# A change to a kernel

A Trainium2 kernel in raw Bass. Each change is traced through the code before it is run; then its result is given, and at the end why.

## The inputs

The reference program's inputs, by name, type and shape:

~~~text
x: float32 [8, 1024, 512]
ctx_1024: float32 [8, 1024, 512]
mask_Bx1x1xS2_bf1: bool [8, 1, 1, 1024]
L0_xattn_Wq: float32 [512, 512]
L0_xattn_Wk: float32 [512, 512]
L0_xattn_Wv: float32 [512, 512]
L0_xattn_Wo: float32 [512, 512]
L0_ffn_W_r: float32 [512, 512]
L0_ffn_W_k: float32 [512, 512]
L0_ffn_W_v: float32 [512, 512]
L0_ffn_mu_r: float32 [512]
L0_ffn_mu_k: float32 [512]
~~~

## The kernel

This version passes the check below. Parts that the changes do not touch are left out, as marked.

~~~python
from contextlib import ExitStack
import concourse.bass as bass
from concourse import mybir
from concourse.alu_op_type import AluOpType as ALU
F32 = mybir.dt.float32
F32R = mybir.dt.float32r
U8 = mybir.dt.uint8
ACT = mybir.ActivationFunctionType
B, L, D = 8, 1024, 512
H, DH = 16, 32
P = 128
C = D // P
BLK = 512
NB = L // BLK
TT = BLK // P
HG = P // DH
G = H // HG
QT = L // P
KC = L // P
NG = B * G
STACK = 3 * DH + 1
EPS = 1e-5
SCALE = float(1.0 / DH ** 0.5)
MASKED = float(2.0 ** 120)
def products(nc, out, stat, mov):
    n = 0
    for c in range(C):
        for s, m in ((1, 0), (0, 1), (0, 0)):
            last = nc.tensor.matmul(out, stat(s, c), mov(m, c), start=n == 0, stop=n == 3 * C - 1)
            n += 1
    return last
def make_identity(nc, ident, made):
    nc.gpsimd.memset(ident[:], 0.0).then_inc(made, 1)
    nc.gpsimd.wait_ge(made, 1)
    nc.gpsimd.affine_select(out=ident[:], in_=ident[:], compare_op=ALU.not_equal, fill=1.0, base=0,
                            pattern=[[-1, P]], channel_multiplier=1).then_inc(made, 1)
def prepare_weights(nc, tag, weights, halves, ident, identity_made, first, mask=None, mask_rows=None):
    with ExitStack() as ctx:
        nat = [ctx.enter_context(nc.sbuf_tensor(f"{tag}_nat{k}", [P, C, D], F32)) for k in range(len(weights))]
        banks = [ctx.enter_context(nc.psum_tensor(f"{tag}_bank{k}", [P, D], F32)) for k in range(4)]
        loaded = [ctx.enter_context(nc.semaphore(f"{tag}_loaded{k}")) for k in range(len(weights))]
        transposed = ctx.enter_context(nc.semaphore(f"{tag}_transposed"))
        high_made = ctx.enter_context(nc.semaphore(f"{tag}_high"))
        low_made = ctx.enter_context(nc.semaphore(f"{tag}_low"))
        if mask is not None:
            mask_in = ctx.enter_context(nc.sbuf_tensor("mask_in", [B, L], U8))
            mask_row = ctx.enter_context(nc.sbuf_tensor("mask_row", [B, L], F32R))
            mask_loaded = ctx.enter_context(nc.semaphore("mask_loaded"))
            mask_made = ctx.enter_context(nc.semaphore("mask_made"))
            mask_stored = ctx.enter_context(nc.semaphore("mask_stored"))
        block = ctx.enter_context(nc.Block())
        @block.sync
        def _(sp):
            for k, w in enumerate(weights):
                sp.dma_start(nat[k][:], w.rearrange("(o p) c -> p o c", p=P)).then_inc(loaded[k], 16)
            if mask is not None:
                sp.dma_start(mask_in[:], mask.rearrange("b x y k -> (b x y) k")).then_inc(mask_loaded, 16)
                sp.wait_ge(mask_made, 1)
                for g in range(G):
                    sp.dma_start(mask_rows.rearrange("(b g) k -> g b k", g=G)[g],
                                 mask_row[:].bitcast(F32)).then_inc(mask_stored, 16)
                sp.wait_ge(mask_stored, 16 * G)
        @block.gpsimd
        def _(pool):
            if first:
                make_identity(nc, ident, identity_made)
        @block.tensor
        def _(pe):
            pe.wait_ge(identity_made, 2)
            for k in range(len(weights)):
                pe.wait_ge(loaded[k], 16)
                for c in range(C):
                    n = k * C + c
                    if n >= 4:
                        pe.wait_ge(low_made, n - 3)
                    for o in range(C):
                        last = nc.tensor.transpose(banks[n % 4][:, o * P:(o + 1) * P],
                                                   nat[k][:, o, c * P:(c + 1) * P], ident[:])
                    last.then_inc(transposed, 1)
        @block.scalar
        def _(act):
            for k in range(len(weights)):
                for c in range(C):
                    n = k * C + c
                    act.wait_ge(transposed, n + 1)
                    nc.scalar.activation(halves[k][0][:, c, :], banks[n % 4][:], ACT.Copy).then_inc(high_made, 1)
        @block.vector
        def _(dve):
            for k in range(len(weights)):
                for c in range(C):
                    n = k * C + c
                    dve.wait_ge(high_made, n + 1)
                    nc.vector.tensor_tensor(halves[k][1][:, c, :], banks[n % 4][:],
                                            halves[k][0][:, c, :].bitcast(F32), ALU.subtract).then_inc(low_made, 1)
            if mask is not None:
                dve.wait_ge(mask_loaded, 16)
                nc.vector.tensor_scalar(mask_row[:], mask_in[:], MASKED, -MASKED, ALU.mult, ALU.add).then_inc(mask_made, 1)
def project(nc, x, ctx_in, wq, wk, wv, ident, q_half, k_half, v_rows, q_scale=SCALE):
    with ExitStack() as ctx:
        def sb(name, shape, dt=F32):
            return ctx.enter_context(nc.sbuf_tensor("a_" + name, shape, dt))
        def sem(name):
            return ctx.enter_context(nc.semaphore("a_" + name))
# ... lines 104 to 115 left out
        t_bank = [ctx.enter_context(nc.psum_tensor(f"a_t{k}", [P, BLK], F32)) for k in range(2)]
        p_bank = [ctx.enter_context(nc.psum_tensor(f"a_p{k}", [P, BLK], F32)) for k in range(6)]
        x_loaded = [sem(f"x_loaded{j}") for j in range(NB)]
        c_loaded = [sem(f"c_loaded{j}") for j in range(NB)]
        PB = 3 * C
# ... lines 121 to 139 left out
        def _(sp):
            def load_x(i, j):
                sp.dma_start(x_in[j][:], x[i, j * BLK:(j + 1) * BLK, :].rearrange("(t p) c -> p t c", p=P)
                             ).then_inc(x_loaded[j], 16)
            def load_c(i, j):
                sp.dma_start(c_in[j][:], ctx_in[i, j * BLK:(j + 1) * BLK, :].rearrange("(t p) c -> p t c", p=P)
                             ).then_inc(c_loaded[j], 16)
            def store(i, j):
                n = NB * i + j
                for first, out, half, stored in ((0, q_out, q_half, q_stored), (C, k_out, k_half, k_stored)):
                    sp.wait_ge(bank_free, n * PB + (6 + first + C))
                    for s in range(2):
                        sp.dma_start(half[s][i, :, :, j * BLK:(j + 1) * BLK], out[s][:].bitcast(F32)
                                     ).then_inc(stored, 16)
                sp.wait_ge(bank_free, n * PB + (6 + PB))
                for g in range(G):
                    sp.dma_start(v_rows[i, g, :, j * TT:(j + 1) * TT, :], v_out[:, :, g * P:(g + 1) * P]
                                 ).then_inc(v_stored, 16)
            for j in range(NB):
                load_x(0, j)
                load_c(0, j)
            with sp.Fori(0, B - 1) as i:
                for j in range(NB):
                    sp.wait_ge(c_turned, (NB * i + j) * C + C)
                    load_c(i + 1, j)
                    sp.wait_ge(x_turned, (NB * i + j) * C + C)
                    load_x(i + 1, j)
                    store(i, j)
            for j in range(NB):
                store(B - 1, j)
            sp.wait_ge(q_stored, 32 * (NB * B + 1))
            sp.wait_ge(k_stored, 32 * (NB * B + 1))
            sp.wait_ge(v_stored, 16 * G * (NB * B + 1))
        @block.tensor
        def _(pe):
            def turn(src, i, j, before, turned):
                for c in range(C):
                    pe.wait_ge(t_free, (NB * i + j) * 2 * C + (before + c + 1))
                    for tt in range(TT):
                        last = nc.tensor.transpose(t_bank[c % 2][:, tt * P:(tt + 1) * P],
                                                   src[:, tt, c * P:(c + 1) * P], ident[:])
                    last.then_inc(turned, 1)
            def turn_x(i, j):
                pe.wait_ge(normalised, (NB * i + j) + 1)
                turn(x_in[j], i, j, 0, x_turned)
            def turn_c(i, j):
                pe.wait_ge(c_loaded[j], i * 16 + 16)
                turn(c_in[j], i, j, C, c_turned)
            def stage(i, j, ahead):
                n = NB * i + j
                turn_c(i, j)
                for first, w, src in ((0, wq, xT), (C, wk, cT)):
                    pe.wait_ge(t_free, n * 2 * C + (2 + C + first))
                    for o in range(C):
                        pe.wait_ge(bank_free, n * PB + (first + o + 1))
                        products(nc, p_bank[(first + o) % 6][:], lambda s, c: w[s][:, c, o * P:(o + 1) * P],
                                 lambda s, c: src[s][:, c, :]).then_inc(projected, 1)
                if ahead:
                    turn_x(*ahead)
                for tt in range(TT):
                    pe.wait_ge(bank_free, n * PB + (2 * C + tt + 1))
                    products(nc, p_bank[(2 * C + tt) % 6][:], lambda s, c: cT[s][:, c, tt * P:(tt + 1) * P],
                             lambda s, c: wv[s][:, c, :]).then_inc(projected, 1)
            turn_x(0, 0)
            with pe.Fori(0, B - 1) as i:
                stage(i, 0, (i, 1))
                stage(i, 1, (i + 1, 0))
            stage(B - 1, 0, (B - 1, 1))
            stage(B - 1, 1, None)
        @block.gpsimd
        def _(pool):
            nc.gpsimd.memset(power[:], -0.5).then_inc(power_made, 1)
            pool.wait_ge(power_made, 1)
            with pool.Fori(0, NB * B) as n:
                pool.wait_ge(variance_made, n + 1)
                nc.gpsimd.tensor_tensor(rstd[:], variance[:], power[:], ALU.pow).then_inc(rstd_made, 1)
        @block.scalar
        def _(act):
            act.sem_inc(q_stored, 32)
            act.sem_inc(k_stored, 32)
            def split_high(i, j, dst, turned):
                for c in range(C):
                    act.wait_ge(turned, (NB * i + j) * C + (c + 1))
                    nc.scalar.activation(dst[:, c, :], t_bank[c % 2][:], ACT.Copy).then_inc(turned_high, 1)
            def stage(i, j, ahead):
                n = NB * i + j
                split_high(i, j, cT[0], c_turned)
                for out, stored, first, scale in ((q_out, q_stored, 0, SCALE), (k_out, k_stored, C, 1.0)):
                    act.wait_ge(stored, n * 32 + 32)
                    for o in range(C):
                        act.wait_ge(projected, n * PB + (first + o + 1))
                        nc.scalar.activation(out[0][:, o, :], p_bank[(first + o) % 6][:], ACT.Copy, scale=scale
                                             ).then_inc(out_high, 1)
                if ahead:
                    split_high(*ahead, xT[0], x_turned)
            split_high(0, 0, xT[0], x_turned)
            with act.Fori(0, B - 1) as i:
                stage(i, 0, (i, 1))
                stage(i, 1, (i + 1, 0))
            stage(B - 1, 0, (B - 1, 1))
            stage(B - 1, 1, None)
        @block.vector
        def _(dve):
            dve.sem_inc(t_free, 2)
            dve.sem_inc(bank_free, 6)
            dve.sem_inc(v_stored, 16 * G)
            def moments_of(i, j):
                n = NB * i + j
                dve.wait_ge(x_loaded[j], i * 16 + 16)
                for tt in range(TT):
                    last = nc.vector.bn_stats(stats[:, tt, :], x_in[j][:, tt, :])
                last.then_inc(stats_made, 1)
                dve.wait_ge(stats_made, n + 1)
                dve.sem_inc(stats_seen, 1)
                for tt in range(TT):
                    last = nc.vector.bn_aggr(moments[:, tt, :], stats[:, tt, :])
                last.then_inc(moments_made, 1)
                dve.wait_ge(moments_made, n + 1)
                nc.vector.tensor_scalar(variance[:], moments[:, :, 1], EPS, None, ALU.add).then_inc(variance_made, 1)
            def normalise(i, j):
                dve.wait_ge(rstd_made, (NB * i + j) + 1)
                for tt in range(TT):
                    last = nc.vector.tensor_scalar(x_in[j][:, tt, :], x_in[j][:, tt, :], moments[:, tt, 0:1],
                                                   rstd[:, tt:tt + 1], ALU.subtract, ALU.mult)
                last.then_inc(normalised, 1)
            def split_low(i, j, before, dst):
                for c in range(C):
                    dve.wait_ge(turned_high, (NB * i + j) * 2 * C + (before + c + 1))
                    nc.vector.tensor_tensor(dst[1][:, c, :], t_bank[c % 2][:], dst[0][:, c, :].bitcast(F32),
                                            ALU.subtract).then_inc(t_free, 1)
            def stage(i, j, ahead):
                n = NB * i + j
                split_low(i, j, C, cT)
                if ahead:
                    moments_of(*ahead)
                for out, first, scale in ((q_out, 0, SCALE), (k_out, C, 1.0)):
                    for o in range(C):
                        dve.wait_ge(out_high, n * 2 * C + (first + o + 1))
                        nc.vector.scalar_tensor_tensor(out[1][:, o, :], p_bank[(first + o) % 6][:], scale,
                                                       out[0][:, o, :].bitcast(F32), ALU.mult, ALU.subtract
                                                       ).then_inc(bank_free, 1)
                    if ahead and first == 0:
                        normalise(*ahead)
                if ahead:
                    split_low(*ahead, 0, xT)
                dve.wait_ge(v_stored, n * (16 * G) + 16 * G)
                for tt in range(TT):
                    dve.wait_ge(projected, n * PB + (2 * C + tt + 1))
                    nc.vector.tensor_copy(v_out[:, tt, :], p_bank[(2 * C + tt) % 6][:]).then_inc(bank_free, 1)
            moments_of(0, 0)
            normalise(0, 0)
            split_low(0, 0, 0, xT)
            with dve.Fori(0, B - 1) as i:
                stage(i, 0, (i, 1))
                stage(i, 1, (i + 1, 0))
            stage(B - 1, 0, (B - 1, 1))
            stage(B - 1, 1, None)
def attend(nc, q_half, k_half, v_rows, mask_rows, inverse_rows, ident, attended):
    with ExitStack() as ctx:
        def sb(name, shape, dt=F32):
            return ctx.enter_context(nc.sbuf_tensor("b_" + name, shape, dt))
        def sem(name):
            return ctx.enter_context(nc.semaphore("b_" + name))
        U = KC * HG
        TILES = HG * QT
        M0, M1, TURN = 2, 27, 28
        SUMS, INVERT, DIVIDE = 4, 12, TURN
        PARTS = 4
        RING = 4
        ADDED = 6
        A = HG * (ADDED - 1)
        W = HG * L // P
        q_stack = [sb(f"q_stack{p}", [STACK + 2, HG, L], F32R) for p in range(2)]
        k_stack = [sb(f"k_stack{p}", [STACK + 2, HG, L], F32R) for p in range(2)]
        v_in = [sb(f"v_in{p}", [P, KC, P]) for p in range(2)]
        prob = [sb(f"prob{k}", [P, HG, L]) for k in range(RING)]
        acc = [sb(f"acc{p}", [P, HG, L]) for p in range(2)]
        neg_max = sb("neg_max", [P, TILES])
        max_half = [sb(f"max_half{s}", [TILES, P], F32R) for s in range(2)]
        ones_block = sb("ones_block", [P, DH])
        sums = sb("sums", [P, L])
        sums_in = sb("sums_in", [P, W])
        inverse = sb("inverse", [P, W])
        inverse_wide = sb("inverse_wide", [P, L])
        raw = sb("raw", [P, L])
        result = [sb(f"result{p}", [P, L]) for p in range(2)]
        m_bank = [ctx.enter_context(nc.psum_tensor(f"b_m{k}", [P, L], F32)) for k in range(2)]
        score = [ctx.enter_context(nc.psum_tensor(f"b_score{k}", [P, BLK], F32)) for k in range(2)]
        out_bank = ctx.enter_context(nc.psum_tensor("b_out", [P, L], F32))
# ... lines 329 to 349 left out
        block = ctx.enter_context(nc.Block())
        def uses(first, last):
            found = []
            for u in range(U):
                if not last and M0 <= u < M1:
                    found += [(u, "tile", n) for n in range(TILES * (u - M0) // (M1 - M0), TILES * (u - M0 + 1) // (M1 - M0))]
                if not first and u in (SUMS, SUMS + 1):
                    found.append((u, "sums", u - SUMS))
                if not last and u == TURN:
                    found.append((u, "turn", 0))
            return found
        START = [(0, "tile", n) for n in range(TILES)] + [(0, "turn", 0)]
        FIRST, MIDDLE, LAST, END = uses(True, False), uses(False, False), uses(False, True), [
            (0, "sums", 0), (0, "sums", 1)]
        def used(g, plan):
            if plan is START:
                return 0
            if plan is FIRST:
                return len(START)
            before = len(START) + len(FIRST) - len(MIDDLE)
            return g * len(MIDDLE) + (before + (len(LAST) - len(MIDDLE) if plan is END else 0))
        def slot(p, plan, n):
            g = 2 - p if plan is MIDDLE else NG - 1 if plan is LAST else NG if plan is END else 0
            return (used(g, plan) + n) % 2
        def read(g, plan, kind):
            return used(g, plan) + (2 + max(n for n, use in enumerate(plan) if use[1] == kind) + 1)
        def filled(g, plan, kind):
            return read(g, plan, kind) - 2
        def groups(eng, group):
            group(0, 0, FIRST)
            with eng.Fori(0, NG // 2 - 1) as i:
                group(i * 2 + 1, 1, MIDDLE)
                group(i * 2 + 2, 0, MIDDLE)
            group(NG - 1, 1, LAST)
        LOADS = 7
        @block.sync
        def _(sp):
            def load_head(g, p, h):
                done = head_loaded[p][h]
                for stack, half, order in ((q_stack, q_half, (0, 0, 1)), (k_stack, k_half, (0, 1, 0))):
                    for r, s in enumerate(order):
                        sp.dma_start(stack[p][r * DH:(r + 1) * DH, h, :].bitcast(F32), half[s][g, h * DH:(h + 1) * DH, :]
                                     ).then_inc(done, 16)
                sp.dma_start(k_stack[p][STACK - 1:STACK, h, :].bitcast(F32), mask_rows[g].rearrange("(a k) -> a k", a=1)
                             ).then_inc(done, 16)
            def load_v(g, p):
                sp.dma_start(v_in[p][:], v_rows[g]).then_inc(v_loaded[p], 16)
            def set_maxima(g, p, plan):
                sp.wait_ge(m_free, read(g if plan is START else g - 1, plan, "turn"))
                for s in range(2):
                    sp.dma_start(q_stack[p][STACK + s:STACK + s + 1, :, :].bitcast(F32), max_half[s][:].bitcast(F32)
                                 ).then_inc(max_set, 16)
            def spread_inverse(g, plan):
                sp.wait_ge(m_free, read(g + 1, plan, "sums"))
                for h in range(HG):
                    sp.dma_start(sums_in[h * DH:(h + 1) * DH, :], sums[h * DH:h * DH + 1, :]).then_inc(sums_moved, 16)
                sp.wait_ge(inverse_made, g + 1)
                sp.dma_start(inverse_rows[g].rearrange("h (a w) -> (h a) w", w=W), inverse[:]).then_inc(inverse_stored, 16)
                sp.wait_ge(inverse_stored, g * 16 + 16)
                sp.wait_ge(divided, g + 1)
                for h in range(HG):
                    sp.dma_start(inverse_wide[h * DH:(h + 1) * DH, :],
                                 inverse_rows[g, h:h + 1, :].broadcast_to([DH, L])).then_inc(inverse_loaded, 16)
            def store(g, p):
                sp.wait_ge(divided, g + 2)
                sp.dma_start(attended[g], result[p][:]).then_inc(stored[p], 16)
            def group(g, p, plan):
                if plan is not FIRST:
                    if plan is MIDDLE:
                        for h in range(HG):
                            sp.wait_ge(scored, g * (2 * U) - 2 * (HG - 1 - h))
                            load_head(g + 1, 1 - p, h)
                        sp.wait_ge(gathered, g * (PARTS * KC) + PARTS * RING)
                        load_v(g + 1, 1 - p)
                    spread_inverse(g - 1, plan)
                if plan is not LAST:
                    set_maxima(g + 1, 1 - p, plan)
                if plan is not FIRST:
                    store(g - 1, 1 - p)
            sp.wait_ge(ones_made, 1)
            for p in range(2):
                for stack, first, rows in ((q_stack, STACK - 1, 1), (k_stack, STACK, 2)):
                    sp.dma_start(stack[p][first:first + rows, :, :].bitcast(F32),
                                 prob[0][0:rows, :, :]).then_inc(ones_set, 16)
            for p in range(2):
                for h in range(HG):
                    load_head(p, p, h)
                load_v(p, p)
            set_maxima(0, 0, START)
            groups(sp, group)
            spread_inverse(NG - 1, END)
            store(NG - 1, 1)
            for p in range(2):
                sp.wait_ge(stored[p], 16 * (NG // 2 + 1))
        @block.tensor
        def _(pe):
            def unit(g, p, u, half):
                if u == 0 and half == 0:
                    pe.wait_ge(max_set, g * 32 + 32)
                h, kc = u % HG, u // HG
                nc.tensor.matmul(score[half][:], k_stack[p][:, h, kc * P:(kc + 1) * P],
                                 q_stack[p][:, h, half * BLK:(half + 1) * BLK], start=True, stop=True).then_inc(scored, 1)
            def gather(g, p, kc, part):
                if kc == 0 and part == 0:
                    pe.wait_ge(raw_made, g + 1)
                    pe.wait_ge(v_loaded[p], (g - p) * 8 + 16)
                pe.wait_ge(exp_made, g * (2 * U) + (2 * (kc * HG + HG) + (part * 2 // PARTS) - 1))
                at = slice(part * L // PARTS, (part + 1) * L // PARTS)
                for h in range(HG):
                    last = nc.tensor.matmul(out_bank[h * DH:(h + 1) * DH, at],
                                            v_in[p][:, kc, h * DH:(h + 1) * DH], prob[kc % RING][:, h, at],
                                            tile_position=(0, h * DH),
                                            start=kc == 0 and part % 2 == 0,
                                            stop=kc == KC - 1 and part % 2 == 1)
                last.then_inc(gathered, 1)
            def m_use(g, p, plan, n):
                _, kind, k = plan[n]
                bank = m_bank[slot(p, plan, n)]
                pe.wait_ge(m_free, used(g, plan) + (n + 1))
                if kind == "tile":
                    after = (g, p) if plan is START else (g + 1, 1 - p)
                    h, qt = k // QT, k % QT
                    if qt == 0:
                        pe.wait_ge(head_loaded[after[1]][h], (after[0] - after[1]) * (8 * LOADS) + 16 * LOADS)
                    for half in range(2):
                        last = nc.tensor.matmul(bank[:, half * BLK:(half + 1) * BLK],
                                                q_stack[after[1]][0:STACK, h, qt * P:(qt + 1) * P],
                                                k_stack[after[1]][0:STACK, h, half * BLK:(half + 1) * BLK], start=True, stop=True)
                elif kind == "turn":
                    pe.wait_ge(m_free, used(g, plan) + (n + 2))
                    last = nc.tensor.transpose(bank[0:TILES, 0:P], neg_max[:], ident[:])
                else:
                    pe.wait_ge(last_added, g * HG)
                    pe.wait_ge(pool_added, (g + 1) * A)
                    for r, part in enumerate((prob[ADDED % RING], acc[1 - p])):
                        for h in range(HG):
                            last = nc.tensor.matmul(bank[h * DH:(h + 1) * DH, 0:BLK], ones_block[:], part[:, h, k * BLK:(k + 1) * BLK],
                                                    start=r == 0, stop=r == 1, tile_position=(0, h * DH))
                last.then_inc(m_filled, 1)
            def group(g, p, plan):
                for u in range(U):
                    here = [n for n, use in enumerate(plan) if use[0] == u]
                    cut = len(here) // 2
                    for half in range(2):
                        pe.wait_ge(exp_made, g * (2 * U) + (2 * u + half + 1))
                        if u + 1 < U:
                            unit(g, p, u + 1, half)
                        elif plan is not LAST:
                            unit(g + 1, 1 - p, 0, half)
                        if half == 0:
# ... lines 500 to 503 left out
                            elif u > HG:
                                for part in ((0,), (1,), (2, 3))[u - HG - 1]:
                                    gather(g, p, 0, part)
                            elif u < HG and plan is not FIRST:
                                gather(g - 1, 1 - p, KC - 1, u)
                            for n in here[cut:][:len(here) % 2]:
                                m_use(g, p, plan, n)
                        else:
                            for n in here[cut + len(here) % 2:]:
                                m_use(g, p, plan, n)
            pe.sem_inc(gathered, PARTS * RING)
            pe.wait_ge(block_made, 1)
            pe.wait_ge(ones_set, 64)
            for n in range(len(START)):
                m_use(0, 0, START, n)
            unit(0, 0, 0, 0)
            unit(0, 0, 0, 1)
            groups(pe, group)
            for part in range(PARTS):
                gather(NG - 1, 1, KC - 1, part)
            for n in range(len(END)):
                m_use(NG, 0, END, n)
        @block.gpsimd
        def _(pool):
            nc.gpsimd.memset(prob[0][0:2, :, :], 1.0).then_inc(ones_made, 1)
            nc.gpsimd.memset(ones_block[:], 1.0).then_inc(block_made, 1)
            pool.sem_inc(pool_added, A)
            def group(g, p, plan):
                if plan is not FIRST:
                    pool.wait_ge(m_filled, filled(g - 1, MIDDLE, "sums"))
                for kc in range(1, ADDED):
                    for h in range(HG):
                        pool.wait_ge(exp_made, g * (2 * U) + 2 * (kc * HG + h + 1))
                        if kc > 1:
                            pool.wait_ge(pool_added, (g + 1) * A + (HG * (kc - 2) + h + 1))
                        nc.gpsimd.tensor_tensor(acc[p][:, h, :], prob[0][:, h, :] if kc == 1 else acc[p][:, h, :],
                                                prob[kc % RING][:, h, :], ALU.add).then_inc(pool_added, 1)
            groups(pool, group)
        @block.scalar
        def _(act):
            act.sem_inc(raw_made, 1)
            act.wait_ge(ones_set, 64)
            def maxima_high(g, p, plan):
                act.wait_ge(m_filled, read(g if plan is START else g - 1, plan, "turn") - 2)
                if plan is not START:
                    act.wait_ge(max_set, g * 32)
                nc.scalar.activation(max_half[0][:], m_bank[slot(p, plan, len(plan) - 1)][0:TILES, 0:P], ACT.Copy
                                     ).then_inc(max_high, 1)
            def group(g, p, plan):
                for u in range(U):
                    h, kc = u % HG, u // HG
                    if h == 0:
                        act.wait_ge(gathered, g * (PARTS * KC) + (PARTS * kc + PARTS))
                    if kc >= RING:
                        act.wait_ge(pool_added, (g + 1) * A + (HG * (max(kc - RING, 1) - 1) + h + 1))
                    elif kc + KC - RING < ADDED:
                        act.wait_ge(pool_added, g * A + (HG * (kc + KC - RING - 1) + h + 1))
                    elif plan is not FIRST and h == 0:
                        act.wait_ge(m_filled, filled(g, plan, "sums"))
                    for half in range(2):
                        act.wait_ge(scored, g * (2 * U) + (2 * u + half + 1))
                        nc.scalar.activation(prob[kc % RING][:, h, half * BLK:(half + 1) * BLK], score[half][:], ACT.Exp
                                             ).then_inc(exp_made, 1)
                        if plan is not LAST and (u, half) == (TURN + 1, 0):
                            maxima_high(g + 1, p, plan)
                    if plan is not FIRST and u == HG:
                        act.wait_ge(divided, g)
                        act.wait_ge(gathered, g * (PARTS * KC) + PARTS * RING)
                        nc.scalar.activation(raw[:], out_bank[:], ACT.Copy).then_inc(raw_made, 1)
            maxima_high(0, 0, START)
            groups(act, group)
            act.wait_ge(divided, NG)
            act.wait_ge(gathered, NG * (PARTS * KC) + PARTS * RING)
            nc.scalar.activation(raw[:], out_bank[:], ACT.Copy).then_inc(raw_made, 1)
        @block.vector
        def _(dve):
            dve.sem_inc(m_free, 2)
            dve.sem_inc(divided, 1)
            dve.sem_inc(sums_moved, 16)
            for p in range(2):
                dve.sem_inc(stored[p], 16)
            def m_use(g, p, plan, n):
                _, kind, k = plan[n]
                bank = m_bank[slot(p, plan, n)]
                dve.wait_ge(m_filled, used(g, plan) + (n + 1))
                if kind == "tile":
                    nc.vector.tensor_reduce(neg_max[:, k:k + 1], bank[:], mybir.AxisListType.X, ALU.max, negate=True
                                            ).then_inc(m_free, 1)
                elif kind == "turn":
                    dve.wait_ge(max_high, g + (1 if plan is START else 2))
                    nc.vector.tensor_tensor(max_half[1][:], bank[0:TILES, 0:P], max_half[0][:].bitcast(F32), ALU.subtract
                                            ).then_inc(m_free, 1)
                else:
                    if k == 0:
                        dve.wait_ge(sums_moved, (g - 1) * 64 + 16)
                    nc.vector.tensor_copy(sums[:, k * BLK:(k + 1) * BLK], bank[:, 0:BLK]).then_inc(m_free, 1)
            def add_last(g, heads):
                dve.wait_ge(gathered, g * (PARTS * KC) + (PARTS * RING + PARTS * (ADDED + 1)))
                for h in heads:
                    dve.wait_ge(exp_made, g * (2 * U) + 2 * ((KC - 1) * HG + h + 1))
                    nc.vector.tensor_tensor(prob[ADDED % RING][:, h, :], prob[ADDED % RING][:, h, :], prob[(KC - 1) % RING][:, h, :],
                                            ALU.add).then_inc(last_added, 1)
            def invert(g):
                dve.wait_ge(sums_moved, g * 64 + 64 + 16)
                nc.vector.reciprocal(inverse[:], sums_in[:]).then_inc(inverse_made, 1)
            def divide(g, p):
                dve.wait_ge(stored[p], (g - p) * 8 + 16)
                dve.wait_ge(raw_made, g + 2)
                dve.wait_ge(inverse_loaded, g * 64 + 64)
                nc.vector.tensor_tensor(result[p][:], raw[:], inverse_wide[:], ALU.mult).then_inc(divided, 1)
            def group(g, p, plan):
                if plan is not FIRST:
                    add_last(g - 1, range(HG - 1))
                for u in range(U):
                    for n, use in enumerate(plan):
                        if use[0] == u:
                            m_use(g, p, plan, n)
                    if plan is not FIRST and u == M0:
                        add_last(g - 1, range(HG - 1, HG))
                    if plan is not FIRST and u == INVERT:
                        invert(g - 1)
                    if plan is not FIRST and u == DIVIDE:
                        divide(g - 1, 1 - p)
            for n in range(len(START)):
                m_use(0, 0, START, n)
            groups(dve, group)
            add_last(NG - 1, range(HG))
            for n in range(len(END)):
                m_use(NG, 0, END, n)
            invert(NG - 1)
            divide(NG - 1, 1)
def finish(nc, x, attended, mu, wo, wr, wk, wv, ident, out):
    with ExitStack() as ctx:
        def sb(name, shape, dt=F32):
            return ctx.enter_context(nc.sbuf_tensor("c_" + name, shape, dt))
        def sem(name):
            return ctx.enter_context(nc.semaphore("c_" + name))
        a_in = sb("a_in", [P, G, BLK])
        a_half = [sb(f"a_half{s}", [P, G, BLK], F32R) for s in range(2)]
        x1 = [sb(f"x1_{j}", [P, TT, D]) for j in range(NB)]
        xn = sb("xn", [P, TT, D])
        xT = sb("xT", [P, C, 1 + BLK])
        part = [sb(f"part{c}", [P, BLK]) for c in range(3)]
        mixed = [sb(f"mixed{c}", [P, BLK]) for c in range(C)]
        xk = [sb(f"xk{s}", [P, C, BLK], F32R) for s in range(2)]
        xr = [sb(f"xr{s}", [P, C, BLK], F32R) for s in range(2)]
        act_sq = [sb(f"act_sq{o}", [P, BLK]) for o in range(C)]
        kact = [sb(f"kact{s}", [P, C, BLK], F32R) for s in range(2)]
        gate = sb("gate", [P, TT, D])
        final = sb("final", [P, TT, D])
        mus = [sb(f"mu{k}", [P, C]) for k in range(2)]
        rest = [sb(f"rest{k}", [P, C]) for k in range(2)]
        stats = sb("stats", [P, TT, 6])
        moments = sb("moments", [P, TT, 2])
        variance = sb("variance", [P, TT])
        power = sb("power", [P, TT])
        rstd = sb("rstd", [P, TT])
        t_bank = [ctx.enter_context(nc.psum_tensor(f"c_t{k}", [P, BLK], F32)) for k in range(2)]
        a_bank = [ctx.enter_context(nc.psum_tensor(f"c_a{k}", [P, BLK], F32)) for k in range(2)]
        v_bank = [ctx.enter_context(nc.psum_tensor(f"c_v{k}", [P, BLK], F32)) for k in range(4)]
        mu_loaded = sem("mu_loaded")
        rest_made = sem("rest_made")
        a_loaded = sem("a_loaded")
        x_loaded = [sem(f"x_loaded{j}") for j in range(NB)]
        a_high = sem("a_high")
        a_low = sem("a_low")
        o_done = sem("o_done")
        x1_made = sem("x1_made")
        stats_made = sem("stats_made")
        stats_seen = sem("stats_seen")
        moments_made = sem("moments_made")
        variance_made = sem("variance_made")
        power_made = sem("power_made")
        rstd_made = sem("rstd_made")
        normalised = sem("normalised")
        turned = sem("turned")
        t_free = sem("t_free")
        carried = sem("carried")
        part_made = sem("part_made")
        mix_made = sem("mix_made")
# ... lines 684 to 700 left out
        def _(sp):
            def load_a(i, j):
                sp.dma_start(a_in[:], attended[i, :, :, j * BLK:(j + 1) * BLK].rearrange("g p t -> p g t")
                             ).then_inc(a_loaded, 16)
            def load_x(i, j):
                sp.dma_start(x1[j][:], x[i, j * BLK:(j + 1) * BLK, :].rearrange("(t p) c -> p t c", p=P)
                             ).then_inc(x_loaded[j], 16)
            def stage(i, j, after):
                n = NB * i + j
                if after:
                    sp.wait_ge(a_high, n + 2)
                    sp.wait_ge(a_low, n + 2)
                    load_a(*after)
                sp.wait_ge(final_made, n * TT + 2 * TT)
                sp.dma_start(out[i, j * BLK:(j + 1) * BLK, :].rearrange("(t p) c -> p t c", p=P), final[:]
                             ).then_inc(stored, 16)
                if after:
                    load_x(*after)
            for k in range(2):
                sp.dma_start(mus[k][:], mu[k].rearrange("(c p) -> p c", p=P), allow_slow_non_contiguous=True).then_inc(mu_loaded, 16)
            load_a(0, 0)
            load_x(0, 0)
            load_x(0, 1)
            sp.wait_ge(a_high, 1)
            sp.wait_ge(a_low, 1)
            load_a(0, 1)
            with sp.Fori(0, B - 1) as i:
                stage(i, 0, (i + 1, 0))
                stage(i, 1, (i + 1, 1))
            stage(B - 1, 0, None)
            stage(B - 1, 1, None)
            sp.wait_ge(stored, 16 * (NB * B + 1))
        @block.gpsimd
        def _(pool):
            nc.gpsimd.memset(power[:], -0.5).then_inc(power_made, 1)
            pool.wait_ge(power_made, 1)
            with pool.Fori(0, NB * B) as n:
                pool.wait_ge(a_high, n + 1)
                nc.gpsimd.tensor_tensor(a_half[1][:], a_in[:], a_half[0][:].bitcast(F32), ALU.subtract).then_inc(a_low, 1)
                pool.wait_ge(variance_made, n + 1)
                nc.gpsimd.tensor_tensor(rstd[:], variance[:], power[:], ALU.pow).then_inc(rstd_made, 1)
        @block.tensor
        def _(pe):
            def attention_out(n, before):
                pe.wait_ge(a_low, n + 1)
                for tt in range(TT):
                    pe.wait_ge(v_free, n * (2 * TT) + (before + tt + 1))
                    products(nc, v_bank[tt][:], lambda s, c: a_half[s][:, c, tt * P:(tt + 1) * P],
                             lambda s, c: wo[s][:, c, :]).then_inc(o_done, 1)
            def turn(n):
                pe.wait_ge(normalised, n + 1)
                for c in range(C):
                    pe.wait_ge(t_free, n * C + (c + 1))
                    for tt in range(TT):
                        last = nc.tensor.transpose(t_bank[c % 2][:, tt * P:(tt + 1) * P], xn[:, tt, c * P:(c + 1) * P], ident[:])
                    last.then_inc(turned, 1)
            def stage(n, ahead):
                pe.wait_ge(mix_low, n * (2 * C) + C)
                for o in range(C):
                    pe.wait_ge(a_free, n * (C + TT) + (o + 1))
                    products(nc, a_bank[o % 2][:], lambda s, c: wk[s][:, c, o * P:(o + 1) * P],
                             lambda s, c: xk[s][:, c, :]).then_inc(k_done, 1)
                if ahead:
                    attention_out(n + 1, -TT)
                pe.wait_ge(mix_low, n * (2 * C) + 2 * C)
                for tt in range(TT):
                    pe.wait_ge(a_free, n * (C + TT) + (C + tt + 1))
                    products(nc, a_bank[tt % 2][:], lambda s, c: xr[s][:, c, tt * P:(tt + 1) * P],
                             lambda s, c: wr[s][:, c, :]).then_inc(r_done, 1)
                if ahead:
                    turn(n + 1)
                pe.wait_ge(kact_low, n * C + 2 * C)
                for tt in range(TT):
                    pe.wait_ge(v_free, n * (2 * TT) + ((2 if ahead else 1) * TT + tt + 1))
                    products(nc, v_bank[tt][:], lambda s, c: kact[s][:, c, tt * P:(tt + 1) * P],
                             lambda s, c: wv[s][:, c, :]).then_inc(v_done, 1)
            attention_out(0, 0)
            turn(0)
            with pe.Fori(0, NB * B - 1) as n:
                stage(n, True)
            stage(NB * B - 1, False)
        @block.scalar
        def _(act):
            def a_split(n, first=False):
                act.wait_ge(a_loaded, n * 16 + 16)
                if not first:
                    act.wait_ge(o_done, n * TT)
                nc.scalar.activation(a_half[0][:], a_in[:], ACT.Copy).then_inc(a_high, 1)
            def turned_copy(n):
                act.wait_ge(carried, n + 1)
                for c in range(C):
                    act.wait_ge(turned, n * C + (c + 1))
                    nc.scalar.activation(xT[:, c, 1:1 + BLK], t_bank[c % 2][:], ACT.Copy).then_inc(t_free, 1)
            def mix_split(n, k):
                for c in range(C):
                    act.wait_ge(mix_made, n * (2 * C) + (k * C + c + 1))
                    nc.scalar.activation((xk, xr)[k][0][:, c, :], mixed[c][:], ACT.Copy).then_inc(mix_high, 1)
            def square_high(n, o):
                act.wait_ge(square_made, n * C + (o + 1))
                nc.scalar.activation(kact[0][:, o, :], act_sq[o][:], ACT.Copy).then_inc(kact_high, 1)
            def stage(n, ahead):
                if ahead:
                    a_split(n + 1)
                for o in range(C):
                    act.wait_ge(k_done, n * C + (o + 1))
                    act.wait_ge(kact_low, n * C + (o + 1))
                    nc.scalar.activation(act_sq[o][:], a_bank[o % 2][:], ACT.Relu).then_inc(a_free, 1)
                    if o:
                        square_high(n, o - 1)
                square_high(n, C - 1)
                act.wait_ge(final_made, n * TT + TT)
                for tt in range(TT):
                    act.wait_ge(r_done, n * TT + (tt + 1))
                    nc.scalar.activation(gate[:, tt, :], a_bank[tt % 2][:], ACT.Sigmoid).then_inc(a_free, 1)
                if ahead:
                    turned_copy(n + 1)
                    mix_split(n + 1, 0)
                    mix_split(n + 1, 1)
            a_split(0, first=True)
            turned_copy(0)
            mix_split(0, 0)
            mix_split(0, 1)
            with act.Fori(0, NB * B - 1) as n:
                stage(n, True)
            stage(NB * B - 1, False)
        @block.vector
        def _(dve):
# ... lines 828 to 838 left out
            def residual(i, j, before):
# ... lines 840 to 853 left out
                dve.wait_ge(moments_made, n + 1)
                nc.vector.tensor_scalar(variance[:], moments[:, :, 1], EPS, None, ALU.add).then_inc(variance_made, 1)
                dve.wait_ge(rstd_made, n + 1)
                for tt in range(TT):
# ... lines 858 to 860 left out
            def mix(n, k):
                m = n * (2 * C) + k * C
                def part_of(c):
                    dve.wait_ge(t_free, n * C + (2 + c + 1))
                    if c == 3:
                        dve.wait_ge(mix_made, m + 1)
                    nc.vector.tensor_scalar(part[c % 3][:], xT[:, c, 0:BLK], rest[1 - k][:, c:c + 1], None, ALU.mult
                                            ).then_inc(part_made, 1)
                def whole(c):
# ... lines 870 to 889 left out
            def stage(i, j, ahead):
                n = NB * i + j
                def square(o):
                    dve.wait_ge(a_free, n * (C + TT) + (2 + o + 1))
                    nc.vector.tensor_tensor(act_sq[o][:], act_sq[o][:], act_sq[o][:], ALU.mult).then_inc(square_made, 1)
                def square_low(o):
                    dve.wait_ge(kact_high, n * C + (o + 1))
                    nc.vector.tensor_tensor(kact[1][:, o, :], act_sq[o][:], kact[0][:, o, :].bitcast(F32), ALU.subtract
                                            ).then_inc(kact_low, 1)
                square(0)
                for o in range(1, C):
                    square(o)
                    square_low(o - 1)
                square_low(C - 1)
                if ahead:
                    i1, j1 = ahead
                    residual(i1, j1, -TT)
                    mix(NB * i1 + j1, 0)
                    mix(NB * i1 + j1, 1)
                    carry(j1)
                dve.wait_ge(stored, n * 16 + 16)
                dve.wait_ge(a_free, n * (C + TT) + (2 + C + TT))
                for tt in range(TT):
                    dve.wait_ge(v_done, n * TT + (tt + 1))
                    nc.vector.tensor_tensor(final[:, tt, :], v_bank[tt][:], gate[:, tt, :], ALU.mult).then_inc(v_free, 1)
                for tt in range(TT):
                    dve.wait_ge(v_free, n * (2 * TT) + (TT + (2 if ahead else 1) * TT + tt + 1))
                    nc.vector.tensor_tensor(final[:, tt, :], final[:, tt, :], x1[j][:, tt, :], ALU.add).then_inc(final_made, 1)
            residual(0, 0, 0)
            mix(0, 0)
            mix(0, 1)
            carry(0)
            with dve.Fori(0, B - 1) as i:
                stage(i, 0, (i, 1))
                stage(i, 1, (i + 1, 0))
            stage(B - 1, 0, (B - 1, 1))
            stage(B - 1, 1, None)
def block_program(nc, x, context, mask, wq, wk, wv, wo, wr, wkf, wvf, mu_r, mu_k, out):
    q_half = [nc.dram_tensor(f"q_half{s}", (B, G, P, L), F32) for s in range(2)]
    k_half = [nc.dram_tensor(f"k_half{s}", (B, G, P, L), F32) for s in range(2)]
    v_rows = nc.dram_tensor("v_rows", (B, G, P, KC, P), F32)
    mask_rows = nc.dram_tensor("mask_rows", (NG, L), F32)
    inverse_rows = nc.dram_tensor("inverse_rows", (NG, HG, L), F32)
    attended = nc.dram_tensor("attended", (NG, P, L), F32)
    with ExitStack() as ctx:
        ident = ctx.enter_context(nc.sbuf_tensor("ident", [P, P], F32))
        identity_made = ctx.enter_context(nc.semaphore("identity_made"))
        with ExitStack() as scope:
            w = [[scope.enter_context(nc.sbuf_tensor(f"qkv_w{k}_{s}", [P, C, D], F32R)) for s in range(2)] for k in range(3)]
            prepare_weights(nc, "qkv", [wq, wk, wv], w, ident, identity_made, True, mask, mask_rows.ap())
            project(nc, x, context, w[0], w[1], w[2], ident,
                    [t.ap().rearrange("b g p t -> b p g t") for t in q_half],
                    [t.ap().rearrange("b g p t -> b p g t") for t in k_half], v_rows.ap())
        attend(nc, [t.ap().rearrange("b g p t -> (b g) p t") for t in q_half],
               [t.ap().rearrange("b g p t -> (b g) p t") for t in k_half],
               v_rows.ap().rearrange("b g p c d -> (b g) p c d"), mask_rows.ap(), inverse_rows.ap(), ident,
               attended.ap())
        with ExitStack() as scope:
            w = [[scope.enter_context(nc.sbuf_tensor(f"ork_w{k}_{s}", [P, C, D], F32R)) for s in range(2)] for k in range(4)]
            prepare_weights(nc, "ork", [wo, wr, wkf, wvf], w, ident, identity_made, False)
            finish(nc, x, attended.ap().rearrange("(b g) p t -> b g p t", g=G), (mu_r, mu_k), w[0], w[1], w[2], w[3],
                   ident, out)
_INS = ['x', 'ctx_1024', 'mask_Bx1x1xS2_bf1', 'L0_xattn_Wq', 'L0_xattn_Wk', 'L0_xattn_Wv', 'L0_xattn_Wo',
        'L0_ffn_W_r', 'L0_ffn_W_k', 'L0_ffn_W_v', 'L0_ffn_mu_r', 'L0_ffn_mu_k']
def kernel(**inputs):
    import numpy as _np
    import concourse.bacc as _bacc
    from concourse import mybir as _mybir
    from concourse.bass_utils import run_bass_kernel_spmd as _run
    nc = _bacc.Bacc("TRN2", target_bir_lowering=False, num_devices=1)
    arrays, args = {}, []
    for name in _INS:
        a = _np.ascontiguousarray(inputs[name])
        arrays[f"in_{name}_dram"] = a
        args.append(nc.dram_tensor(f"in_{name}_dram", a.shape, _mybir.dt.from_np(a.dtype), kind="ExternalInput").ap())
    args.append(nc.dram_tensor("out_0_dram", (8, 1024, 512), _mybir.dt.float32, kind="ExternalOutput").ap())
    block_program(nc, *args)
    r = _run(nc, [arrays], core_ids=[0])
    return r.results[0]["out_0_dram"]
~~~

## The check

Each version is built for the chip and then run in the instruction-level simulator with its race detector on. The run must end, and the outputs must be finite and agree with the reference within bounds. A version can fail by a data race, a semaphore race, a deadlock, NaN or inf, wrong values, a read of memory that it has not written, or a refusal by the build. The simulator fills memory that was never written with NaN and refuses most reads of bytes that still belong to an earlier tile. The race detector takes semaphore waits and drains, with what follows from them, as order. Queue order serves between TensorE's matmuls and transposes, except in the row-tile case below; on another engine it does not order a compute instruction's write after an earlier compute instruction's read, whatever the distance. It also counts as data races, when nothing orders them, two engines on one PSUM bank and 32-partition quadrant, reads included; two matmuls from different row tiles of one tiling mode into one bank and quadrant; and two Pool instructions in which different Q7 cores both read or both write the same 16 partitions, the cores being counted from each operand's start partition. A wait on an engine's compute instruction covers its earlier compute instructions. Most reads of SBUF or PSUM bytes last written under another tensor's name are refused, padding included.

## Change 1, to the kernel above

~~~diff
--- before.py
+++ after.py
@@ -34,11 +34,16 @@
     nc.gpsimd.wait_ge(made, 1)
     nc.gpsimd.affine_select(out=ident[:], in_=ident[:], compare_op=ALU.not_equal, fill=1.0, base=0,
                             pattern=[[-1, P]], channel_multiplier=1).then_inc(made, 1)
-def prepare_weights(nc, tag, weights, halves, ident, identity_made, first, mask=None, mask_rows=None):
+def weight_space(nc, ctx, tag, count):
+    nat = [ctx.enter_context(nc.sbuf_tensor(f"{tag}_nat{k}", [P, C, D], F32)) for k in range(count)]
+    loaded = [ctx.enter_context(nc.semaphore(f"{tag}_loaded{k}")) for k in range(count)]
+    return nat, loaded
+def load_weights(sp, weights, nat, loaded):
+    for k, w in enumerate(weights):
+        sp.dma_start(nat[k][:], w.rearrange("(o p) c -> p o c", p=P)).then_inc(loaded[k], 16)
+def prepare_weights(nc, tag, weights, nat, loaded, halves, ident, identity_made, started, mask=None, mask_rows=None):
     with ExitStack() as ctx:
-        nat = [ctx.enter_context(nc.sbuf_tensor(f"{tag}_nat{k}", [P, C, D], F32)) for k in range(len(weights))]
         banks = [ctx.enter_context(nc.psum_tensor(f"{tag}_bank{k}", [P, D], F32)) for k in range(4)]
-        loaded = [ctx.enter_context(nc.semaphore(f"{tag}_loaded{k}")) for k in range(len(weights))]
         transposed = ctx.enter_context(nc.semaphore(f"{tag}_transposed"))
         high_made = ctx.enter_context(nc.semaphore(f"{tag}_high"))
         low_made = ctx.enter_context(nc.semaphore(f"{tag}_low"))
@@ -51,8 +56,7 @@
         block = ctx.enter_context(nc.Block())
         @block.sync
         def _(sp):
-            for k, w in enumerate(weights):
-                sp.dma_start(nat[k][:], w.rearrange("(o p) c -> p o c", p=P)).then_inc(loaded[k], 16)
+            load_weights(sp, weights[started:], nat[started:], loaded[started:])
             if mask is not None:
                 sp.dma_start(mask_in[:], mask.rearrange("b x y k -> (b x y) k")).then_inc(mask_loaded, 16)
                 sp.wait_ge(mask_made, 1)
@@ -62,7 +66,7 @@
                 sp.wait_ge(mask_stored, 16 * G)
         @block.gpsimd
         def _(pool):
-            if first:
+            if mask is not None:
                 make_identity(nc, ident, identity_made)
         @block.tensor
         def _(pe):
@@ -294,7 +298,7 @@
                 stage(i, 1, (i + 1, 0))
             stage(B - 1, 0, (B - 1, 1))
             stage(B - 1, 1, None)
-def attend(nc, q_half, k_half, v_rows, mask_rows, inverse_rows, ident, attended):
+def attend(nc, q_half, k_half, v_rows, mask_rows, inverse_rows, ident, attended, weights, nat, loaded):
     with ExitStack() as ctx:
         def sb(name, shape, dt=F32):
             return ctx.enter_context(nc.sbuf_tensor("b_" + name, shape, dt))
@@ -435,6 +439,7 @@
                 for h in range(HG):
                     load_head(p, p, h)
                 load_v(p, p)
+            load_weights(sp, weights, nat, loaded)
             set_maxima(0, 0, START)
             groups(sp, group)
             spread_inverse(NG - 1, END)
@@ -632,7 +637,7 @@
                 m_use(NG, 0, END, n)
             invert(NG - 1)
             divide(NG - 1, 1)
-def finish(nc, x, attended, mu, wo, wr, wk, wv, ident, out):
+def finish(nc, x, attended, mu, wo, wr, wk, wv, ident, spare, out):
     with ExitStack() as ctx:
         def sb(name, shape, dt=F32):
             return ctx.enter_context(nc.sbuf_tensor("c_" + name, shape, dt))
@@ -649,8 +654,7 @@
         xr = [sb(f"xr{s}", [P, C, BLK], F32R) for s in range(2)]
         act_sq = [sb(f"act_sq{o}", [P, BLK]) for o in range(C)]
         kact = [sb(f"kact{s}", [P, C, BLK], F32R) for s in range(2)]
-        gate = sb("gate", [P, TT, D])
-        final = sb("final", [P, TT, D])
+        gate, final = spare
         mus = [sb(f"mu{k}", [P, C]) for k in range(2)]
         rest = [sb(f"rest{k}", [P, C]) for k in range(2)]
         stats = sb("stats", [P, TT, 6])
@@ -936,19 +940,27 @@
         identity_made = ctx.enter_context(nc.semaphore("identity_made"))
         with ExitStack() as scope:
             w = [[scope.enter_context(nc.sbuf_tensor(f"qkv_w{k}_{s}", [P, C, D], F32R)) for s in range(2)] for k in range(3)]
-            prepare_weights(nc, "qkv", [wq, wk, wv], w, ident, identity_made, True, mask, mask_rows.ap())
+            with ExitStack() as space:
+                nat, loaded = weight_space(nc, space, "qkv", 3)
+                prepare_weights(nc, "qkv", [wq, wk, wv], nat, loaded, w, ident, identity_made, 0, mask, mask_rows.ap())
             project(nc, x, context, w[0], w[1], w[2], ident,
                     [t.ap().rearrange("b g p t -> b p g t") for t in q_half],
                     [t.ap().rearrange("b g p t -> b p g t") for t in k_half], v_rows.ap())
-        attend(nc, [t.ap().rearrange("b g p t -> (b g) p t") for t in q_half],
-               [t.ap().rearrange("b g p t -> (b g) p t") for t in k_half],
-               v_rows.ap().rearrange("b g p c d -> (b g) p c d"), mask_rows.ap(), inverse_rows.ap(), ident,
-               attended.ap())
         with ExitStack() as scope:
-            w = [[scope.enter_context(nc.sbuf_tensor(f"ork_w{k}_{s}", [P, C, D], F32R)) for s in range(2)] for k in range(4)]
-            prepare_weights(nc, "ork", [wo, wr, wkf, wvf], w, ident, identity_made, False)
+            later = [wo, wr, wkf, wvf]
+            early = len(later) // 2
+            nat, loaded = weight_space(nc, scope, "o", early)
+            attend(nc, [t.ap().rearrange("b g p t -> (b g) p t") for t in q_half],
+                   [t.ap().rearrange("b g p t -> (b g) p t") for t in k_half],
+                   v_rows.ap().rearrange("b g p c d -> (b g) p c d"), mask_rows.ap(), inverse_rows.ap(), ident,
+                   attended.ap(), later[:early], nat, loaded)
+            w = [[scope.enter_context(nc.sbuf_tensor(f"ork_w{k}_{s}", [P, C, D], F32R)) for s in range(2)]
+                 for k in range(len(later))]
+            with ExitStack() as space:
+                nat1, loaded1 = weight_space(nc, space, "k", len(later) - early)
+                prepare_weights(nc, "ork", later, nat + nat1, loaded + loaded1, w, ident, identity_made, early)
             finish(nc, x, attended.ap().rearrange("(b g) p t -> b g p t", g=G), (mu_r, mu_k), w[0], w[1], w[2], w[3],
-                   ident, out)
+                   ident, nat, out)
 _INS = ['x', 'ctx_1024', 'mask_Bx1x1xS2_bf1', 'L0_xattn_Wq', 'L0_xattn_Wk', 'L0_xattn_Wv', 'L0_xattn_Wo',
         'L0_ffn_W_r', 'L0_ffn_W_k', 'L0_ffn_W_v', 'L0_ffn_mu_r', 'L0_ffn_mu_k']
 def kernel(**inputs):
~~~

### Trace

1. The diff, hunk by hunk.
   - `weight_space` creates `{tag}_nat{k}` [P, C, D] F32 (8192 bytes per partition each) and `{tag}_loaded{k}`. `load_weights` issues the DMAs.
   - `prepare_weights` receives `nat`, `loaded` and `started`, and no longer creates the first two.
   - Its SP body loads only from index `started` on.
   - `make_identity` is now tied to `mask is not None`.
   - `attend` takes `weights, nat, loaded`, and SP issues `load_weights` after the first head and v loads.
   - `finish` takes `spare`; `gate, final = spare` replaces two [P, TT, D] buffers.
   - `block_program` places a `space` scope around the qkv preparation. It allocates `o_nat0/1` before `attend`, then `ork_w*`, then `k_nat0/1`, and passes `nat` to `finish`.

2. Arguments. The qkv call passes `nat, loaded, w, ident, identity_made, 0, mask, mask_rows.ap()`, which matches the signature. `weights[0:]` covers all three weights. The ork call passes `later, nat + nat1, loaded + loaded1, w, ident, identity_made, early` with early = 2. SP then loads `weights[2:]` = wkf, wvf into `k_nat0`, `k_nat1`, incrementing `k_loaded0`, `k_loaded1`. `nat + nat1` makes a new list, so `nat` still has two members for `gate, final = spare`. The `finish` call gives `ident, nat, out` for `ident, spare, out`. New names such as `o_nat0` and `k_loaded1` match no printed name; `k_half0` and the `a_`, `b_`, `c_` names differ.

3. Identity. Is it still made exactly once? The qkv call has a mask, so Pool raises `identity_made` to 2. The ork call has mask None, so no second memset occurs, and `pe.wait_ge(identity_made, 2)` is met by the value carried over from the first block. This is also evidence that a semaphore held by an outer scope keeps its count across blocks.

4. Space in `attend`, in bytes per partition. ident 512; `o_nat` 2 x 8192 = 16384, running 16896. q_stack and k_stack are four buffers of 4 x 1024 x 4 = 16384: 65536, running 82432. v_in 2 x 4096: 90624. prob 4 x 16384: 156160. acc 2 x 16384: 188928. neg_max 32 x 4 = 128: 189056. max_half 2 x 512: 190080. ones_block 128: 190208. sums 4096: 194304. sums_in and inverse, 128 each: 194560. inverse_wide 4096: 198656. raw 4096: 202752. result 8192: 210944. The Trainium skill's SBUF page gives about 208 KiB usable, 212992 bytes, leaving 2048. Could the 21 hidden lines 329 to 349 hold a buffer? The names used in `attend` without a printed definition are ones_made, ones_set, block_made, head_loaded, v_loaded, max_set, max_high, m_free, m_filled, scored, exp_made, gathered, raw_made, pool_added, last_added, sums_moved, inverse_made, inverse_stored, inverse_loaded, divided, stored. That is 21 names, all semaphores, one per line. No buffer is left over.

5. Space in `finish`. ident 512, ork_w 8 x 8192 = 65536, `o_nat` 16384: 82432. a_in 8192, a_half 16384, x1 16384, xn 8192: 131584. xT 4 x 513 x 4 = 8208: 139792. part 6144, mixed 8192: 154128. xk 16384, xr 16384: 186896. act_sq 8192, kact 16384: 211472. The small ones (mus, rest, stats, moments, variance, power, rstd) give 32 + 32 + 96 + 32 + 48 = 240: 211712. Before the change gate and final contributed the same 16384, so the total is unchanged and already fit. It also exceeds the new 210944 of `attend`, so that one fits without depending on the exact limit. During ork preparation the sum is 512 + 16384 + 65536 + 16384 = 98816.

6. The new DMAs in `attend`. `load_weights(sp, weights, nat, loaded)` writes `o_nat0` and `o_nat1`, after `sp.wait_ge(ones_made, 1)`. Those bytes held `qkv_w` tensors, read by PE in `project`. Is a late PE read of `qkv_w` possible? `project` ends its block before `attend`'s block, and its DVE copies out of `p_bank` wait on `projected` up to the last product, NB * B * PB = 192. PE reaches 192 only after its last read of the weights. SP in `project` waits for `bank_free` 6 + 192 in the last `store`, so the same queue that issues the new DMA has seen those copies, and through them the products. The x transposes read no weight. The order holds through semaphores even without the block boundary.

7. Earlier tenants outside the `qkv_w` range. `o_nat0/1` start directly above ident and take 16384 bytes; `qkv_w0_0` and `qkv_w0_1` took the same 16384. They were written by ACT and DVE in the qkv preparation, which PE's products come after. No `a_` buffer overlaps the new destination.

8. Does anything in `attend` touch `o_nat`? No line but `load_weights`. Its completion feeds only `loaded[k]`, so no count of `done`, `v_loaded` or `max_set` changes: head_loaded still gets 7 x 16 = 112 per head and `set_maxima` still brings max_set to 32. There is no wait before the two DMAs, so no cycle can form.

9. Is it a fault that no engine waits for them before `attend` ends? The destination buffers and semaphores belong to `scope`, which outlives `attend`, so the bytes are not handed over in flight. In the ork block PE runs `pe.wait_ge(loaded[k], 16)` for k = 0, 1 on the `o_loaded` semaphores. One DMA per semaphore gives exactly 16, and the Trainium skill's DMA page says the full 16 means all data landed. For k = 2, 3 the waits meet the `k_loaded` increments issued in that block. No two DMAs share one of these semaphores.

10. The transpose loop by hand. k = 0: n = 0..3, banks 0..3, reads `o_nat0`. k = 1, n = 4: waits low_made 1. Middle k = 2, n = 8: waits low_made 5, reads `k_nat0`. Last k = 3, n = 15: waits low_made 12. `halves` has four entries. Nothing but the source name moved.

11. Lifetimes. `k_nat` is freed after `prepare_weights` returns, and the `c_` tensors then take its bytes. In the old code the `ork_nat` bytes were likewise passed to `c_` tensors. PE's last read of `k_nat1` precedes transposed = 16, which ACT waits for, and DVE through high_made. SP could load a_in at once in `finish`, and only the block boundary orders that; the same boundary orders the `b_` buffers' handover to `k_nat`. Could a semaphore be freed while pending? `k_loaded` was waited on by PE at 16 each.

12. `gate` and `final` on `o_nat0` and `o_nat1`. Shapes: C = TT = 4, so [P, 4, 512] F32 fits every slice. ACT's Sigmoid writes `gate[:, tt, :]` before DVE multiplies, and DVE waits a_free past all TT sigmoids. DVE writes `final` before its own add, through the v_free wait, and SP stores after final_made. Every byte read was rewritten under the same tensor name. Is PE still reading `o_nat0` when ACT first writes gate? ACT's own waits in the ork preparation, `act.wait_ge(transposed, n + 1)` up to 16, cover all transposes. DVE waits high_made up to 16, which follows them. The loading DMA was seen by PE before those transposes. Both first writes are ordered.

13. Hidden lines: carry, group, low, mix, residual and whole are partly unseen, but the diff changes none of them and printed counts are untouched. The semaphore total grows by two in `attend`, about thirty names there against the 256 on the core, of which some are reserved.

14. Weighing. No fault was found. The riskiest access is the pair of DMAs into `o_nat` in flight across blocks, closed by `pe.wait_ge(loaded[k], 16)` on outer-scope semaphores; the tight SBUF sum is closed by 210944 being below `finish`'s 211712. The remaining doubt is how block ends treat an outstanding DMA. The forecast is a pass.

Verdict before the run: it passes the check (chance of passing: 91 in 100).

### Result

The version passed the check.

## Why change 1 passed

A near version was refused by the build:

~~~text
AssertionError: ran out of SBUF while allocating tensor b_inverse_wide (dt.float32[128, 1024]); need 4096B, have 1888B (base=227456, top=229344)
  line 977, in kernel: block_program(nc, *args)
  line 954, in block_program: attend(nc, [t.ap().rearrange("b g p t -> (b g) p t") for t in q_half],
  line 327, in attend: inverse_wide = sb("inverse_wide", [P, L])
  line 304, in sb: return ctx.enter_context(nc.sbuf_tensor("b_" + name, shape, dt))
~~~

From that version to this one (the hunks that bear on the fault; 4 others are left out):

~~~diff
--- before.py
+++ after.py
@@ -57,6 +57,6 @@
         @block.sync
         def _(sp):
-            if first:
-                load_weights(sp, weights, nat, loaded)
+            load_weights(sp, weights[started:], nat[started:], loaded[started:])
+            if mask is not None:
                 sp.dma_start(mask_in[:], mask.rearrange("b x y k -> (b x y) k")).then_inc(mask_loaded, 16)
                 sp.wait_ge(mask_made, 1)
@@ -655,6 +655,5 @@
         act_sq = [sb(f"act_sq{o}", [P, BLK]) for o in range(C)]
         kact = [sb(f"kact{s}", [P, C, BLK], F32R) for s in range(2)]
-        gate = sb("gate", [P, TT, D])
-        final = sb("final", [P, TT, D])
+        gate, final = spare
         mus = [sb(f"mu{k}", [P, C]) for k in range(2)]
         rest = [sb(f"rest{k}", [P, C]) for k in range(2)]
@@ -950,15 +949,17 @@
         with ExitStack() as scope:
             later = [wo, wr, wkf, wvf]
+            early = len(later) // 2
+            nat, loaded = weight_space(nc, scope, "o", early)
+            attend(nc, [t.ap().rearrange("b g p t -> (b g) p t") for t in q_half],
+                   [t.ap().rearrange("b g p t -> (b g) p t") for t in k_half],
+                   v_rows.ap().rearrange("b g p c d -> (b g) p c d"), mask_rows.ap(), inverse_rows.ap(), ident,
+                   attended.ap(), later[:early], nat, loaded)
+            w = [[scope.enter_context(nc.sbuf_tensor(f"ork_w{k}_{s}", [P, C, D], F32R)) for s in range(2)]
+                 for k in range(len(later))]
             with ExitStack() as space:
-                nat, loaded = weight_space(nc, space, "ork", len(later))
-                attend(nc, [t.ap().rearrange("b g p t -> (b g) p t") for t in q_half],
-                       [t.ap().rearrange("b g p t -> (b g) p t") for t in k_half],
-                       v_rows.ap().rearrange("b g p c d -> (b g) p c d"), mask_rows.ap(), inverse_rows.ap(), ident,
-                       attended.ap(), later, nat, loaded)
-                w = [[scope.enter_context(nc.sbuf_tensor(f"ork_w{k}_{s}", [P, C, D], F32R)) for s in range(2)]
-                     for k in range(len(later))]
-                prepare_weights(nc, "ork", later, nat, loaded, w, ident, identity_made, False)
+                nat1, loaded1 = weight_space(nc, space, "k", len(later) - early)
+                prepare_weights(nc, "ork", later, nat + nat1, loaded + loaded1, w, ident, identity_made, early)
             finish(nc, x, attended.ap().rearrange("(b g) p t -> b g p t", g=G), (mu_r, mu_k), w[0], w[1], w[2], w[3],
-                   ident, out)
+                   ident, nat, out)
 _INS = ['x', 'ctx_1024', 'mask_Bx1x1xS2_bf1', 'L0_xattn_Wq', 'L0_xattn_Wk', 'L0_xattn_Wv', 'L0_xattn_Wo',
         'L0_ffn_W_r', 'L0_ffn_W_k', 'L0_ffn_W_v', 'L0_ffn_mu_r', 'L0_ffn_mu_k']
~~~

The place that the change fills further is SBUF inside `attend`, where the staging buffers now stay alive beside all `b_` tensors. Each `o_nat` tensor takes 4 * 512 * 4 = 8192 bytes per partition.

The near version opened `weight_space(nc, space, "ork", len(later))`, four buffers or 32768 bytes, before `attend`. The build stopped at `b_inverse_wide` with base 227456 and top 229344: 1888 bytes free, 4096 needed. This version allocates `early = len(later) // 2` = 2, which lowers that base by 16384 to 211072. The tensors from `inverse_wide` on need 4096 + 4096 + 8192 = 16384, so `attend` ends at 227456 and 1888 bytes remain. The rule, that live tensors must end below the top, comes from the message.

`finish` must fit as well, with `o_nat` still live. `gate, final = spare` reuses exactly those 16384 bytes, so its total does not grow.

Ordering holds too. SP passes the last `bank_free` wait of `project`, 198, before it overwrites old weight bytes. PE runs `pe.wait_ge(loaded[k], 16)` on one semaphore per DMA before it reads. `weights[started:]` loads the other two. ACT's `transposed` waits and DVE's `high_made` waits, both up to 16, cover the transposes before `gate` and `final` are rewritten.

On a chip. No chip run of this version is shown, and a pass in the simulator leaves that open.

The trace in hindsight. The forecast was right. Steps 4 and 5 decided it: 210944 bytes in `attend`, below the 211712 of `finish`. Both sums recount correctly.

Step 4 is false in "leaving 2048": the message gives 1888 left. The printed tensors sum to 210944 before `b_inverse_wide` in the near version, so its base of 227456 implies an offset of 16512 and a usable 212832, not 212992.

Step 8 is false in "There is no wait before the two DMAs": `sp.wait_ge(ones_made, 1)` precedes them, as step 6 says. It closes no cycle, since Pool's first memset raises it.

Step 4 inferred the left-out lines from 21 names. The result settles the fit, and that DMAs which no engine awaits before the block ends pass this checker when they are awaited in a later block.

To carry over. When staging buffers are allocated earlier to prefetch across a phase, add up every tensor live in that phase and in the later ones, and check that each load is still awaited on its own semaphore before the first read and that reused buffers are past their last reader.
